# A change to a kernel

A Trainium2 kernel in raw Bass. Each change is traced through the code before it is run; then its result is given, and at the end why.

## The inputs

From the reference program:

~~~python
kernel_name = 'mk_seq_preln_d2_jaxref_r4_8d7461'
~~~

The reference program's inputs, by name, type and shape:

~~~text
L0_attn_X: float32 [8, 512, 256]
L0_attn_w_G: float32 [8, 4, 256]
L0_attn_b_G: float32 [8, 4]
L0_attn_w_K: float32 [8, 64, 256]
L0_attn_w_V: float32 [8, 64, 256]
L0_attn_w_Q: float32 [8, 64, 256]
L0_attn_w_O: float32 [512, 256]
L0_attn_init_K_rec: float32 [4, 32, 64]
L0_attn_init_V_rec: float32 [4, 32, 64]
L0_ffn_ln1_weight: float32 [256]
L0_ffn_ln1_bias: float32 [256]
L0_ffn_ln2_weight: float32 [256]
L0_ffn_ln2_bias: float32 [256]
L0_ffn_qkv_weight: float32 [384, 256]
L0_ffn_proj_weight: float32 [256, 256]
L0_ffn_router_weight: float32 [256, 8]
L0_ffn_moe_w1: float32 [8, 256, 512]
L0_ffn_moe_w2: float32 [8, 512, 256]
L1_attn_WQ: float32 [16, 16, 256]
L1_attn_WK: float32 [16, 16, 256]
L1_attn_WV: float32 [16, 16, 256]
L1_attn_WO: float32 [256, 256]
L1_attn_gamma: float32 [256]
L1_attn_beta: float32 [256]
L1_ffn_w_gate: int32 [768, 256]
L1_ffn_w_up: int32 [768, 256]
L1_ffn_w_down: int32 [256, 768]
~~~

## The kernel

This version passes the check below. Parts that the changes do not touch are left out, as marked.

~~~python
from contextlib import ExitStack
import numpy as np
import concourse.bass as bass
from concourse import mybir
F32 = mybir.dt.float32
BF16 = mybir.dt.bfloat16
F16 = mybir.dt.float16
I32 = mybir.dt.int32
U32 = mybir.dt.uint32
ALU = mybir.AluOpType
ACT = mybir.ActivationFunctionType
AX = mybir.AxisListType
P = 128
NB, T, D = 8, 512, 256
NT = NB * T // P
TS = T // P
KC = D // P
# ... lines 18 to 24 left out
QKVW = NKV * (QG + 2) * HD
# ... lines 26 to 35 left out
    def __init__(self, eng, sem, base=0):
        self.eng, self.sem, self.base, self.n = eng, sem, base, 0
    def step(self, ins):
        self.n += 1
        ins.then_inc(self.sem, 1)
        self.eng.wait_ge(self.sem, self.base + self.n)
# ... lines 42 to 47 left out
def pass_gate(k, eng):
    eng.sem_inc(k.gates_passed, 1)
# ... lines 50 to 53 left out
    def sb(self, ctx, name, shape, dt=F32):
        return ctx.enter_context(self.nc.sbuf_tensor(name, shape, dt))
    def ps(self, ctx, name, shape, dt=F32):
        return ctx.enter_context(self.nc.psum_tensor(name, shape, dt))
    def sem(self, ctx, name):
        s = ctx.enter_context(self.nc.semaphore(name))
        if ctx is self.stage:
            self.stage_sems.append(s)
        return s
# ... lines 63 to 67 left out
def build(nc, a, out):
    k = Kernel(nc, a, out)
    with ExitStack() as ctx:
# ... lines 71 to 74 left out
        k.ident = k.sb(ctx, "ident", [P, P])
# ... lines 76 to 93 left out
        with ExitStack() as c2:
            k.HS = k.sb(c2, "HS", [P, NT, D])
# ... lines 96 to 150 left out
def setup(k, following):
    nc, a = k.nc, k.a
    with ExitStack() as ctx:
# ... lines 154 to 159 left out
        def _(sp):
            load_x(k, sp, 0)
            sp.dma_start(k.ident[:, :], a["ident"]).then_inc(const, 16)
# ... lines 163 to 190 left out
def recurrence(k, w, following):
# ... lines 192 to 196 left out
    with ExitStack() as ctx:
# ... lines 198 to 206 left out
        AT = k.sb(ctx, "AT", [P, 2, E0, P])
# ... lines 208 to 264 left out
            def step(i, s, has):
                if has(1):
                    stored(Tile(i, s, 1))
                if has(0):
                    deal(Tile(i, s, 0))
# ... lines 270 to 280 left out
        def _(pool):
# ... lines 282 to 297 left out
            def opened_at(c):
                pool.wait_ge(at_evac, c.t + 1 + 1)
                pool.wait_ge(scan_done, c.t + 1)
                nc.gpsimd.tensor_tensor(seed[:, c.x, :, :], firsts(AT[:, c.x, :, :]), ikv[:, :, c.u * NG:(c.u + 1) * NG],
# ... lines 302 to 304 left out
                nc.gpsimd.tensor_tensor(firsts(AT[:, c.x, :, :]), none, none, ALU.mult).then_inc(opened, 1)
            def step(i, s, has):
                if has(-1):
                    spread(Tile(i, s, -1))
                if has(0):
                    opened_at(Tile(i, s, 0))
                if isinstance(i, int) and i * TS + s in roots_at:
                    for n in roots_at[i * TS + s]:
                        roots(n)
# ... lines 314 to 316 left out
        def _(pe):
            pe.sem_inc(c_ready, 2)
            for _ in range(10):
                pe.matmul(psA[:, 0, :], k.ident[:, :], k.ident[:, :], start=True, stop=True)
            def turned(c):
                pe.wait_ge(xn_ready, c.t + 1)
                pe.wait_ge(t_evac, c.t)
                for h in range(KC):
                    mm = pe.transpose(psT[:, h, :], XN[:, c.x, h * P:(h + 1) * P], k.ident[:, :])
# ... lines 326 to 345 left out
            def decays_turned(c):
                pe.wait_ge(a_made, c.t + 1)
                pe.wait_ge(at_evac, c.t + 1)
                for e in range(E0):
                    mm = pe.transpose(psA[:, e, :], bc(A[:, c.x, e:e + 1], [P, P]), k.ident[:, :])
                mm.then_inc(a_ready, 1)
            def step(i, s, has):
                if has(0):
                    keys_values(Tile(i, s, 0))
                if has(1):
                    turned(Tile(i, s, 1))
                if has(-2):
                    sums(Tile(i, s, -2))
                if has(0):
                    decays_turned(Tile(i, s, 0))
            stream(pe, step)
        @block.scalar
        def _(act):
            act.sem_inc(kv_evac, NP)
            act.sem_inc(at_evac, 1)
            def kept(c, n):
# ... lines 367 to 370 left out
                nc.scalar.copy(KV[:, c.x, h0:h1, 0:P],
                               psKV[n][:, 0:(h1 - h0) * P].rearrange("p (h d) -> p h d", d=P)).then_inc(kv_evac, 1)
            def turned(c):
                act.wait_ge(t_ready, c.t + 1)
                act.wait_ge(xt_stored[c.u], c.i * 16 + 16)
                nc.scalar.copy(XT[:, c.u, :, :], psT).then_inc(t_evac, 1)
# ... lines 377 to 379 left out
            def decays(c):
                act.wait_ge(a_ready, c.t + 1)
                act.wait_ge(scan_done, c.t + 1)
                nc.scalar.activation(AT[:, c.x, :, :], psA[:, :, :], ACT.Relu).then_inc(at_evac, 1)
            def step(i, s, has):
                if has(0):
                    exponential(Tile(i, s, 0))
                    for n in range(NP):
                        kept(Tile(i, s, 0), n)
                if has(1):
                    turned(Tile(i, s, 1))
                if has(0):
                    decays(Tile(i, s, 0))
            stream(act, step)
        @block.vector
        def _(dve):
# ... lines 396 to 433 left out
            def scan(c):
# ... lines 435 to 439 left out
                for e in range(E0):
                    out = k.Rec[:, bass.ds(c.i, 1), L0 + c.u * P:L0 + (c.u + 1) * P, e].rearrange("p a t -> p (a t)")
                    scan = nc.vector.tensor_tensor_scan(out, AT[:, c.x, e, :], psC[c.x][:, e, :], 0.0, ALU.mult, ALU.add)
                scan.then_inc(scan_done, 1)
            def step(i, s, has):
                if has(0):
                    gate_sums(Tile(i, s, 0))
                if has(2):
                    if not isinstance(i, int) and s == TS - 2:
                        dve.wait_ge(x_root, len(groups))
                    normed(Tile(i, s, 2))
                if has(0):
                    gates(Tile(i, s, 0))
                if has(-2):
                    scan(Tile(i, s, -2))
                t = i * TS + s if isinstance(i, int) else None
                if t == -1:
                    measured(groups[1])
                    statistics(1)
                if t in (0, 1, 2):
                    measured(range(2 * TS * (t + 1), 2 * TS * (t + 2)))
                if t == TS - 1:
                    statistics(2)
            stream(dve, step)
def window_attention(k, w):
# ... lines 465 to 478 left out
    with ExitStack() as ctx:
# ... lines 480 to 535 left out
        def _(pool):
# ... lines 537 to 546 left out
            def fetch_next(t):
                pool.wait_ge(b_ready, t * MADE + (LAST_V + 1 - MADE))
                pool.wait_ge(masked, t)
                pass_gate(k, pool)
                fetch(t)
            def cover_next(t):
                pool.wait_ge(r_ready, t + 1)
                pass_gate(k, pool)
# ... lines 555 to 560 left out
            def step(j, s, late):
                if b1 := lagging(j, s, late, 1):
                    normed(b1)
                if late < 0 or not isinstance(j, int) or j < NB // 2 - 1:
                    b = At(j, s, 0)
                    if late >= 0 and b.q == NQ - 3:
                        fetch_next(b.t + 2)
                    if late >= 0 and b.q == NQ - 1:
                        pool.wait_ge(n_done, b.g)
                        cover_next(b.t + 2)
# ... lines 571 to 579 left out
        def _(pe):
# ... lines 581 to 585 left out
            def make(t, n, bank=psB, banks=1):
# ... lines 587 to 594 left out
                else:
                    pe.wait_ge(r_ready, t + 1)
                    for q in range(4 * part, min(4 * part + 4, NQ + 1)):
                        mm = pe.transpose(bank[:, q % 4 * P:(q % 4 + 1) * P],
                                          R[:, q * QB:(q + 1) * QB, :].rearrange("d t e -> d (t e)"), k.ident[:, :])
                mm.then_inc(b_ready, 1)
            def scores(b):
# ... lines 602 to 605 left out
                pass_gate(k, pe)
# ... lines 607 to 612 left out
            def transposes(b):
# ... lines 614 to 616 left out
                for n in range(2 * KEYS // P):
                    mm = pe.transpose(psP[b.q % 2][:, n, :], both[:, n * P:(n + 1) * P], k.ident[:, :])
# ... lines 619 to 636 left out
            def step(j, s, late):
                if late >= 0:
                    b = At(j, s, 0)
                    scores(b)
                if b2 := lagging(j, s, late, 2):
                    transposes(b2)
                if b3 := lagging(j, s, late, 3):
                    values(b3)
                b4 = lagging(j, s, late, 4)
                if b4 and b4.q % 4 == 3:
                    project(b4, 0)
                b5 = lagging(j, s, late, 5)
                if b5 and b5.q % 4 == 3:
                    project(b5, 1)
                if late >= 0 and b.q in made_at and b.following:
                    make(b.t + 1, order.index(made_at[b.q]))
# ... lines 653 to 656 left out
        def _(act):
# ... lines 658 to 660 left out
            def made(t, r, n, bank=psB):
                what, part = order[n]
                act.wait_ge(b_ready, t * MADE + n + 1)
                if what == "Q":
                    pair, half = part // 2, part % 2
                    for x in range(2):
                        ins = nc.scalar.copy(QT[r][0:DK, half * NQ:(half + 1) * NQ, 2 * pair + x, :],
                                             bank[x * DK:(x + 1) * DK, 0:T // 2].rearrange("d (b t) -> d b t", b=NQ))
                else:
                    w = min(4, NQ + 1 - 4 * part)
                    ins = nc.scalar.copy(V[r][:, 4 * part:4 * part + w, :],
# ... lines 672 to 680 left out
            def turned(b):
                act.wait_ge(o_ready, b.g + 1 + 2)
                act.wait_ge(z_ready, b.t * TS + b.q // 4 + 1)
                nc.scalar.copy(YT[:, :, b.q * QB:(b.q + 1) * QB],
                               psO[b.q % 2][:, 0:P].rearrange("p (h t) -> p h t", h=4)).then_inc(y_evac, 1)
            def step(j, s, late):
                if late >= 0:
                    b = At(j, s, 0)
                    exponentials(b)
                if b3 := lagging(j, s, late, 3):
                    turned(b3)
                if late >= 0 and b.q in made_at and b.following:
                    made(b.t + 1, 1 - b.r, order.index(made_at[b.q]))
# ... lines 694 to 697 left out
        def _(dve):
# ... lines 699 to 724 left out
            def add(b):
# ... lines 726 to 730 left out
                pass_gate(k, dve)
                nc.vector.bn_stats(k.BST[:, bass.ds(n, 1), :].rearrange("p a c -> p (a c)"), x).then_inc(z_added, 1)
            def step(j, s, late):
                if b1 := lagging(j, s, late, 1):
                    inverted(b1)
                if late >= 0:
                    maxima(At(j, s, 0))
                if b2 := lagging(j, s, late, 2):
                    turned(b2)
                b6 = lagging(j, s, late, 6)
                if b6 and b6.q % 4 == 3:
                    add(b6)
            turns(dve, step, 6)
def position_attention(k):
    nc, a = k.nc, k.a
    S = NB
    G = 4
    def units(rows):
        return [(s, t, min(t + G, s + 1)) for s in rows for t in range(0, s + 1, G)]
    own_rows_s, own_rows_v = (S - 1,), (S - 1,)
    score_units = units([s for s in range(S) if s not in own_rows_s])
    value_units = units([s for s in range(S) if s not in own_rows_v])
    own_scores, own_values = units(own_rows_s), units(own_rows_v)
    NU = len(score_units)
    NO = len(own_values)
    assert NU == len(value_units) == 10 and NO == len(own_scores) == 2
    parts = ((0, S // 2, S // 2), (S // 2, S, S))
    NI = TS * S
    EARLY, FIRST = 16, 20
    with ExitStack() as ctx:
        k.open_stage(ctx)
        wqkv = k.sb(ctx, "wqkv", [P, KC, QKVW])
        lnqw, lnqb = k.sb(ctx, "ln1w", [P, KC]), k.sb(ctx, "ln1b", [P, KC])
        xmean, xvar, xtmp = k.sb(ctx, "x_mean", [P, NT]), k.sb(ctx, "x_var", [P, NT]), k.sb(ctx, "x_tmp", [P, NT])
        roots = k.sb(ctx, "x_roots", [P, 2, NT])
        shifts = k.sb(ctx, "x_shifts", [P, 2, NT])
        XQ = k.sb(ctx, "q_XN", [P, 4, D])
        XQT = k.sb(ctx, "q_XT", [P, 2, KC, P])
        wp = k.sb(ctx, "wp", [P, KC, D])
        wr = k.sb(ctx, "wr", [P, KC, NE])
        lnw, lnb = k.sb(ctx, "rl_w", [P, KC]), k.sb(ctx, "rl_b", [P, KC])
        sc = k.sb(ctx, "sc", [P, S, S, NH])
        PRs = k.sb(ctx, "a_PR", [P, 2, S, S, NH])
        mx = k.sb(ctx, "a_mx", [P, S, NH])
        prodS = k.sb(ctx, "prodS", [P, 3, G, D])
        prodV = k.sb(ctx, "prodV", [P, 3, G, D])
        ownS = k.sb(ctx, "ownS", [P, G, D])
        ownV = k.sb(ctx, "ownV", [P, NO, G, D])
        AT = k.sb(ctx, "o_AT", [P, 2, KC, P])
        mean, var = k.sb(ctx, "o_mean", [P, S]), k.sb(ctx, "o_var", [P, S])
        tmp, rstd = k.sb(ctx, "o_tmp", [P, S]), k.sb(ctx, "o_rstd", [P, S])
        shift = k.sb(ctx, "o_shift", [P, S])
        scaled = k.sem(ctx, "a_scaled")
        spare = k.sb(ctx, "o_spare", [P, 1])
        XN = k.sb(ctx, "o_XN", [P, 4, D])
        XT = k.sb(ctx, "o_XT", [P, 2, KC, P])
        psA = [k.ps(ctx, f"o_psA{s}", [P, KC, P]) for s in range(2)]
        psH = [k.ps(ctx, f"o_psH{s}", [P, QKVW]) for s in range(2)]
        psQ = k.ps(ctx, "q_psQ", [P, QKVW])
        psT = [k.ps(ctx, f"o_psT{s}", [P, KC, P]) for s in range(2)]
        psL = k.ps(ctx, "o_psL", [P, S, NE])
        weights, steps = k.sem(ctx, "a_weights"), k.sem(ctx, "a_steps")
        s_made, s_summed = k.sem(ctx, "a_s_made"), k.sem(ctx, "a_s_summed")
        sub_ready, exp_ready, p_ready = k.sem(ctx, "a_sub"), k.sem(ctx, "a_exp"), k.sem(ctx, "a_p")
        v_made, v_used = k.sem(ctx, "a_v_made"), k.sem(ctx, "a_v_used")
        own_made, own_used = k.sem(ctx, "a_own_made"), k.sem(ctx, "a_own_used")
        a_evac = k.sem(ctx, "a_a_evac")
        h_ready, h_added = k.sem(ctx, "a_h_ready"), k.sem(ctx, "a_h_added")
        var_ready, root = k.sem(ctx, "a_var_ready"), k.sem(ctx, "a_root")
        xn_ready, t_ready, t_evac = k.sem(ctx, "a_xn_ready"), k.sem(ctx, "a_t_ready"), k.sem(ctx, "a_t_evac")
        l_ready, l_copied = k.sem(ctx, "a_l_ready"), k.sem(ctx, "a_l_copied")
        best_found = k.sem(ctx, "a_best_found")
        q_weights, x_steps, x_var_ready = k.sem(ctx, "q_weights"), k.sem(ctx, "x_steps"), k.sem(ctx, "x_var_ready")
        x_root, x_scaled = k.sem(ctx, "x_root"), k.sem(ctx, "x_scaled")
# ... lines 805 to 810 stand in the diff
        def turns(eng, turn):
            turn(0, True, False, False)
            turn(1, True, True, False)
            for i in range(2, TS):
                turn(i, True, True, True)
            turn(TS, False, True, True)
            turn(TS + 1, False, False, True)
        def token_tile(m):
            return m // S + m % S * TS
        def q_bank(m):
            return (psQ, psH[0], psH[1])[m % 3] if m < EARLY else psQ
        def micro_steps(i, s):
            if i == 0:
                return range(FIRST) if s == 0 else ()
            if i == 1:
                return range(FIRST + 2 * s, min(FIRST + 2 * s + 2, NI + 2))
            return ()
        def row(s, bt):
            return k.QKV[:, bass.ds(bt + s * TS, 1), :].rearrange("p a (g c) -> p (a g) c", g=NKV)
        def fwd(x):
            return x.rearrange("p (g j d) -> p g j d", g=NKV, j=QG)
        def score_product(eng, dst, bt, s, t):
            q = row(s, bt)[:, :, 0:QG * HD].rearrange("p g (j d) -> p g j d", j=QG)
            kk = row(t, bt)[:, :, QG * HD:QG * HD + HD].unsqueeze(2)
            return eng.tensor_tensor(fwd(dst), q, bc(kk, [P, NKV, QG, HD]), ALU.mult)
        def value_product(eng, dst, bt, s, t):
            v = row(t, bt)[:, :, QG * HD + HD:].unsqueeze(2)
            p = PRs[:, bt % 2, s, t, :].rearrange("p (g j) -> p g j", g=NKV).unsqueeze(3)
            return eng.tensor_tensor(fwd(dst), bc(p, [P, NKV, QG, HD]), bc(v, [P, NKV, QG, HD]), ALU.mult)
        @block.sync
        def _(sp):
            sp.dma_start(wqkv[:, :, :], a["qkv1"].rearrange("(k p) n -> p k n", p=P)).then_inc(q_weights, 16)
            sp.dma_start(lnqw[:, :], a["ln1w"]).then_inc(q_weights, 16)
            sp.dma_start(lnqb[:, :], a["ln1b"]).then_inc(q_weights, 16)
            sp.dma_start(wp[:, :, :], a["proj"].rearrange("(k p) n -> p k n", p=P)).then_inc(weights, 16)
            sp.dma_start(wr[:, :, :], a["router"].rearrange("(k p) n -> p k n", p=P)).then_inc(weights, 16)
            sp.dma_start(lnw[:, :], a["ln2w"]).then_inc(weights, 16)
            sp.dma_start(lnb[:, :], a["ln2b"]).then_inc(weights, 16)
            for x in range(4):
                sp.sem_inc(row_stored[x], 16)
            with sp.Fori(0, TS) as j:
                for s in range(S):
                    sp.wait_ge(xn_ready, j * S + s + 1)
                    sp.dma_start(k.rows_dram[bass.ds(j * P + s * T, P), :], XN[:, s % 4, :]).then_inc(row_stored[s % 4], 16)
            for x in range(4):
                sp.wait_ge(row_stored[x], 16 + 16 * TS * S // 4)
        @block.gpsimd
        def _(pool):
            k.clear_finished()
            def turn(i, entering, leaving, last):
                for m in range(NU + 1):
                    if entering and m < NU:
                        s, t0, t1 = score_units[m]
                        pool.wait_ge(q_copied, i * S + s + 1)
                        pool.wait_ge(s_summed, i * NU + m + 1)
                        pass_gate(k, pool)
                        for t in range(t0, t1):
                            ins = score_product(nc.gpsimd, prodS[:, (i * NU + m) % 3, t - t0, :], i, s, t)
                        ins.then_inc(s_made, 1)
                    n = m - 1
                    if leaving and n >= 0:
                        s, t0, t1 = value_units[n]
                        pool.wait_ge(p_ready, (i - 1) * 2 + (1 if s < S // 2 else 2))
                        pool.wait_ge(v_used, i * NU - NU + n + 1)
                        pass_gate(k, pool)
                        for t in range(t0, t1):
                            ins = value_product(nc.gpsimd, prodV[:, ((i - 1) * NU + n) % 3, t - t0, :], i - 1, s, t)
                        ins.then_inc(v_made, 1)
            turns(pool, turn)
        @block.tensor
        def _(pe):
            pe.sem_inc(v_used, 3)
            pe.sem_inc(own_used, NO)
            for _ in range(14):
                pe.matmul(psA[0][:, 0, :], k.ident[:, :], k.ident[:, :], start=True, stop=True)
            pe.wait_ge(q_weights, 48)
            def turned_in(m):
                if m < EARLY:
                    pe.wait_ge(xq_by_dve, m + 1)
                else:
                    pe.wait_ge(xq_by_act, m - EARLY + 1)
                if m >= 2:
                    pe.wait_ge(qt_evac, (m - 1) * KC)
                for c in range(KC):
                    mm = pe.transpose(psT[m % 2][:, c, :], XQ[:, m % 4, c * P:(c + 1) * P], k.ident[:, :])
                mm.then_inc(qt_ready, 1)
            def projected_in(m):
                pe.wait_ge(qt_evac, (m + 1) * KC)
                if m >= EARLY:
                    pe.wait_ge(q_copied, m)
                elif m >= 3:
                    pe.wait_ge(q_copied, m - 2)
                for c in range(KC):
                    mm = pe.matmul(q_bank(m)[:, :], XQT[:, m % 2, c, :], wqkv[:, c, :], start=(c == 0), stop=(c == KC - 1))
                mm.then_inc(q_ready, 1)
            def attended(j, s):
                pe.wait_ge(a_evac, j * S + s + 1)
                own = s in own_rows_v
                us = own_values if own else value_units
                for n, (s_, t0, t1) in enumerate(us):
                    if s_ != s:
                        continue
                    pe.wait_ge(own_made if own else v_made, j * len(us) + n + 1)
                    src = ownV[:, n, :, :] if own else prodV[:, (j * NU + n) % 3, :, :]
                    w = t1 - t0
                    if j == TS - 1 and not own:
                        pe.wait_ge(v_folded, n + 1)
                        w = (w + 1) // 2
                    for t in range(w):
                        for c in range(KC):
                            mm = pe.matmul(psA[s % 2][:, c, :], src[:, t, c * P:(c + 1) * P], k.ident[:, :],
                                           start=(t0 + t == 0 and c == 0), stop=(t1 == s + 1 and t == w - 1 and c == KC - 1),
                                           skip_group_check=True)
# ... lines 924 to 932 stand in the diff
                pe.wait_ge(t_evac, (j * S + s) * KC + KC)
                for c in range(KC):
                    mm = pe.transpose(psT[s % 2][:, c, :], XN[:, s % 4, c * P:(c + 1) * P], k.ident[:, :])
                mm.then_inc(t_ready, 1)
            def logits(j, s):
                pe.wait_ge(t_evac, (j * S + s) * KC + KC + 2 * KC)
                if s == 0:
                    pe.wait_ge(l_copied, j + 1)
                for c in range(KC):
                    mm = pe.matmul(psL[:, s, :], XT[:, s % 2, c, :], wr[:, c, :],
                                   start=(s == 0 and c == 0), stop=(s == S - 1 and c == KC - 1), skip_group_check=True)
                mm.then_inc(l_ready, 1)
            def turn(i, entering, leaving, last):
                if i == 1:
                    pe.wait_ge(weights, 64)
                    pe.wait_ge(q_copied, EARLY)
                for s in range(S + 4):
                    for m in micro_steps(i, s):
                        if m < NI:
                            turned_in(m)
                        if 1 <= m <= NI:
                            projected_in(m - 1)
                    if leaving and s < S:
                        attended(i - 1, s)
                    if leaving and 1 <= s <= S:
                        project(i - 1, s - 1)
                    if last and 3 <= s < S + 3:
                        turned(i - 2, s - 3)
                    if last and s >= 4:
                        logits(i - 2, s - 4)
            turns(pe, turn)
        @block.scalar
        def _(act):
# ... lines 966 to 971 stand in the diff
            act.wait_ge(q_weights, 48)
            def normed_in(m):
                t = token_tile(m)
                act.wait_ge(x_scaled, 2)
                act.wait_ge(qt_ready, m - 3)
                nc.scalar.activation(XQ[:, m % 4, :], k.X[:, t, :], ACT.Identity, bias=shifts[:, 1, t:t + 1],
                                     scale=roots[:, 1, t:t + 1]).then_inc(xq_by_act, 1)
            def turned_in(m):
                act.wait_ge(qt_ready, m + 1)
                if m >= 2:
                    act.wait_ge(q_ready, m - 1)
                for c in range(KC):
                    nc.scalar.activation(XQT[:, m % 2, c, :], psT[m % 2][:, c, :], ACT.Identity, bias=lnqb[:, c:c + 1],
                                         scale=lnqw[:, c:c + 1]).then_inc(qt_evac, 1)
            def copied(m):
                act.wait_ge(q_ready, m + 1)
                nc.scalar.copy(k.QKV[:, token_tile(m), :], q_bank(m)[:, :]).then_inc(q_copied, 1)
            def exponential(i, part):
                s0, s1, t1 = parts[part]
                act.wait_ge(sub_ready, i * 2 + part + 1)
                x = PRs[:, i % 2, s0:s1, 0:t1, :].rearrange("p s t h -> p s (t h)")
                nc.scalar.activation(x, x, ACT.Exp, scale=0.25).then_inc(exp_ready, 1)
            def residual(j, s):
                t = j + s * TS
# ... lines 996 to 1001 stand in the diff
                act.wait_ge(row_stored[s % 4], j * 32 + (s // 4 * 16 + 16))
                hs = k.HS[:, bass.ds(j + s * TS, 1), :].rearrange("p a c -> p (a c)")
                nc.scalar.activation(XN[:, s % 4, :], hs, ACT.Identity, bias=shift[:, s:s + 1],
                                     scale=rstd[:, s:s + 1]).then_inc(xn_ready, 1)
            def turn(i, entering, leaving, last):
                if i == 1:
                    act.wait_ge(weights, 64)
                if last:
                    act.wait_ge(var_ready, i - 1)
                    nc.scalar.activation(var[:, :], var[:, :], ACT.Sqrt).then_inc(root, 1)
                for s in range(S + 3):
                    if last and s < S:
                        normed(i - 2, s)
                    if entering and i and s == 3:
                        exponential(i, 0)
                    for m in micro_steps(i, s):
                        if i == 0 and m == 13:
                            exponential(i, 0)
                        if EARLY <= m < NI:
                            normed_in(m)
                        if 1 <= m <= NI:
                            turned_in(m - 1)
                        if m >= 2:
                            copied(m - 2)
                    if leaving and s < S:
                        residual(i - 1, s)
                    if entering and s == S - 2:
                        exponential(i, 1)
                    if leaving and s < S:
                        j, own = i - 1, s in own_rows_v
                        n = sum(s_ <= s for s_, _, _ in (own_values if own else value_units))
# ... lines 1033 to 1038 stand in the diff
                        act.wait_ge(l_ready, j * S + s2 + 1)
                        for c in range(KC):
                            nc.scalar.activation(XT[:, s2 % 2, c, :], psT[s2 % 2][:, c, :], ACT.Identity,
                                                 bias=lnb[:, c:c + 1], scale=lnw[:, c:c + 1]).then_inc(t_evac, 1)
                if last:
                    act.wait_ge(l_ready, j * S + S + 2)
                    nc.scalar.copy(k.LG[:, :, bass.ds(j, 1), :].rearrange("p s a e -> p s (a e)"),
                                   psL[:, :, :]).then_inc(l_copied, 1)
            turns(act, turn)
# ... lines 1048 to 1054 stand in the diff
            def by_t(x, part):
                s0, s1, t1 = parts[part]
                return x[:, s0:s1, 0:t1, :].rearrange("p s t h -> p s h t")
            def each(part):
                s0, s1, t1 = parts[part]
                return mx[:, s0:s1, :], [P, s1 - s0, NH, t1]
            def summed(src, s, t0, t1):
                return nc.vector.tensor_reduce(sc[:, s, t0:t1, :], src[:, 0:t1 - t0, :].rearrange(
                    "p t (h d) -> p t h d", d=HD), AX.X, ALU.add)
            def own_score(i, n, ch):
                s, t0, t1 = own_scores[n]
                dve.wait_ge(q_copied, i * S + S)
                for t in range(t0, t1):
                    m = ch.mark(score_product(nc.vector, ownS[:, t - t0, :], i, s, t))
                ch.after(m)
                ch.step(summed(ownS, s, t0, t1))
            def own_value(j, n):
                s, t0, t1 = own_values[n]
                dve.wait_ge(own_used, j * NO + n + 1)
                pass_gate(k, dve)
                for t in range(t0, t1):
                    ins = value_product(nc.vector, ownV[:, n, t - t0, :], j, s, t)
                ins.then_inc(own_made, 1)
            def folded(j, n):
                s, t0, t1 = value_units[n]
# ... lines 1080 to 1085 stand in the diff
                    nc.vector.tensor_tensor(x[:, 0:w - kept, :], x[:, 0:w - kept, :], x[:, kept:w, :],
                                            ALU.add).then_inc(v_folded, 1)
            def probabilities(j, part, ch):
                PR = PRs[:, j % 2, :, :, :]
                row, shape = each(part)
                dve.wait_ge(exp_ready, j * 2 + part + 1)
                ch.step(nc.vector.tensor_reduce(row, by_t(PR, part), AX.X, ALU.add))
                ch.step(nc.vector.reciprocal(row, row))
                nc.vector.tensor_tensor(by_t(PR, part), by_t(PR, part), bc(row.unsqueeze(3), shape),
                                        ALU.mult).then_inc(p_ready, 1)
                dve.wait_ge(p_ready, j * 2 + part + 1)
            def maxima(i, part, ch):
                PR = PRs[:, i % 2, :, :, :]
                row, shape = each(part)
                dve.wait_ge(s_summed, i * NU + (4 if part == 0 else NU) + 3)
                ch.step(nc.vector.tensor_reduce(row, by_t(sc, part), AX.X, ALU.max))
                if i >= 2:
                    dve.wait_ge(v_made, (i - 1) * NU)
                    dve.wait_ge(own_made, (i - 1) * NO)
                nc.vector.tensor_tensor(by_t(PR, part), by_t(sc, part), bc(row.unsqueeze(3), shape),
# ... lines 1106 to 1119 stand in the diff
                dve.wait_ge(root, j + 1)
                dve.wait_ge(xn_ready, j * S) if not (isinstance(j, int) and j == 0) else None
                ch.step(nc.vector.reciprocal(rstd[:, :], var[:, :]))
                nc.vector.scalar_tensor_tensor(shift[:, :], mean[:, :], -1.0, rstd[:, :], ALU.mult, ALU.mult).then_inc(scaled, 1)
            def chosen(n):
                if n == 0:
                    dve.wait_ge(l_copied, TS - 1 + 1)
                for m in range(n * (TS - 1), (n + 1) * (TS - 1)):
                    t = m // (TS - 1) * TS + m % (TS - 1)
                    nc.vector.max(k.best[:, t, :], k.LG[:, t // TS, t % TS, :]).then_inc(best_found, 1)
                dve.wait_ge(best_found, (n + 1) * (TS - 1))
# ... lines 1131 to 1137 stand in the diff
            def turn(i, entering, leaving, last):
                before = ENTER * min(i, TS) + LEAVE * max(i - 1, 0) if isinstance(i, int) else i * (ENTER + LEAVE) - LEAVE
                before = before + (i - 2) * LAST if last else before
                ch = Chain(dve, steps, before + 1)
                for n in range(NU):
                    if entering:
                        s, t0, t1 = score_units[n]
                        dve.wait_ge(s_made, i * NU + n + 1)
                        summed(prodS[:, (i * NU + n) % 3, :, :], s, t0, t1).then_inc(s_summed, 1)
                        if i == 0 and n < EARLY - S:
                            normed_in(S + n)
                        own_at = own_score_at if i else own_score_first
                        if n in own_at:
                            own_score(i, own_at[n], ch)
                    if leaving and n == 0:
                        probabilities(i - 1, 1, ch)
                    if last and n == 0:
                        for s in (S - 4, S - 3):
                            add(i - 2, s, ch)
                    if last and n == 1:
                        for s in (S - 2, S - 1):
                            add(i - 2, s, ch)
                    if last and n == 2:
                        statistics(i - 2, ch)
                    if entering and n == 3:
                        maxima(i, 0, ch)
                    if entering and n == 7:
                        probabilities(i, 0, ch)
                    if leaving and n in own_value_at:
                        own_value(i - 1, own_value_at[n])
                    if last and not leaving and n >= 2:
                        chosen(n - 2)
                    if leaving and not entering:
                        folded(i - 1, n)
                    if leaving and n in add_at:
                        add(i - 1, add_at[n], ch)
                if entering:
                    maxima(i, 1, ch)
                assert ch.n == ENTER * entering + LEAVE * leaving + LAST * last, ch.n
            def normed_in(m):
                t = token_tile(m)
                if m >= 4:
                    dve.wait_ge(qt_ready, m - 3)
                nc.vector.tensor_scalar(XQ[:, m % 4, :], k.X[:, t, :], xmean[:, t:t + 1], roots[:, 1, t:t + 1],
                                        ALU.subtract, ALU.mult).then_inc(xq_by_dve, 1)
            def double_norm():
                ch = Chain(dve, x_steps)
                me, mo, ve, vo = k.BST[:, :, 1], k.BST[:, :, 4], k.BST[:, :, 2], k.BST[:, :, 5]
                m1 = ch.mark(nc.vector.tensor_tensor(xtmp[:, :], me, mo, ALU.subtract))
                m2 = ch.mark(nc.vector.tensor_tensor(xvar[:, :], ve, vo, ALU.add))
                m3 = ch.mark(nc.vector.tensor_tensor(xmean[:, :], me, mo, ALU.add))
                ch.after(m1)
                m4 = ch.mark(nc.vector.tensor_tensor(xtmp[:, :], xtmp[:, :], xtmp[:, :], ALU.mult))
                ch.after(m3)
                ch.mark(nc.vector.tensor_scalar(xmean[:, :], xmean[:, :], 0.5, None, ALU.mult))
                ch.after(m4)
                ch.step(nc.vector.scalar_tensor_tensor(xvar[:, :], xtmp[:, :], D / 4.0, xvar[:, :], ALU.mult, ALU.add))
                nc.vector.tensor_scalar(roots[:, 1, :], xvar[:, :], (1.0 + EPS) / D, EPS * EPS, ALU.mult,
                                        ALU.add).then_inc(x_var_ready, 1)
# ... lines 1197 to 1209 left out
def route(k, following, next_w):
# ... lines 1211 to 1214 left out
    with ExitStack() as ctx:
        k.open_stage(ctx)
        before = k.sb(ctx, "before", [P, P])
# ... lines 1218 to 1250 left out
        def warm(pe, times):
            for n in range(times):
                pe.matmul(psW[:, :], before[:, :], k.ident[:, :], start=True, stop=True)
# ... lines 1254 to 1386 left out
def experts(k, weights):
    nc, a = k.nc, k.a
    CH = 2 * P
    NCH = CAP // CH
    with ExitStack() as ctx:
# ... lines 1392 to 1399 left out
        psH = [[k.ps(ctx, f"e_psH{s}{h}", [P, 2, CH]) for h in range(2)] for s in range(2)]
# ... lines 1401 to 1405 left out
        h_ready, h_done = k.sem(ctx, "e_h_ready"), k.sem(ctx, "e_h_done")
# ... lines 1407 to 1428 left out
        def _(pool):
            assert NE == NB
            for g in range(NE * NCH):
# ... lines 1432 to 1437 left out
                if g % NCH == NCH - 1:
                    i = g // NCH
                    x = k.X[:, i * TS:(i + 1) * TS, :]
                    nc.gpsimd.tensor_tensor(x, x, k.HS[:, i * TS:(i + 1) * TS, :], ALU.add)
        @block.tensor
        def _(pe):
            pe.sem_inc(y_ready, N)
            pe.sem_inc(x_ready, 2)
            for n in range(24):
                pe.matmul(psX[:, 0, 0:P], k.ident[:, :], k.ident[:, :], start=True, stop=True)
            def turn(i, c):
                pe.wait_ge(x_loaded[c % 2], i * (32 * N // 2) + 32 * (c // 2 + 1))
                pe.wait_ge(x_evac, (i * N + c) * 2 + 2)
                for j in range(2):
                    for kc in range(KC):
                        mm = pe.transpose(psX[:, kc, j * P:(j + 1) * P], XE[:, c % 2, j, kc * P:(kc + 1) * P], k.ident[:, :])
                mm.then_inc(x_ready, 1)
            def hidden(i, c):
# ... lines 1456 to 1459 left out
                for half in range(2):
                    pe.wait_ge(h_done, (i * N + c) * 2 + half + 1)
                    for m in range(2):
                        for kc in range(KC):
                            f = (half * 2 + m) * P
                            mm = pe.matmul(psH[c % 2][half][:, m, :], w1[:, s, kc, f:f + P], XT[:, c % 2, kc, :],
                                           start=(m == 0 and kc == 0), stop=(m == 1 and kc == KC - 1), skip_group_check=True)
                    mm.then_inc(h_ready, 1)
# ... lines 1468 to 1485 left out
        def _(act):
# ... lines 1487 to 1493 left out
            for g in range(ALL):
                act.wait_ge(y_ready, g + 1 + N - 2)
                for half in range(2):
                    act.wait_ge(h_ready, g * 2 + half + 1)
                    nc.scalar.activation(HT[:, g % 2, 2 * half:2 * half + 2, :], psH[g % 2][half][:, :, :],
# ... lines 1499 to 1559 left out
def retention_swiglu(k, w):
# ... lines 1561 to 1563 left out
    with ExitStack() as ctx:
# ... lines 1565 to 1632 left out
        FIRST, LAST = -3, NT + 4
        def stream(eng, step):
# ... lines 1635 to 1641 left out
            for g in range(NT - TS, LAST):
# ... lines 1643 to 1660 left out
        def _(pe):
            pe.wait_ge(weights, 16 * 10)
            for n in range(44):
                pe.matmul(psK[:, 0, 0, :], causal[:, :], k.ident[:, :], start=True, stop=True)
# ... lines 1665 to 1676 left out
            def turn(x, f):
                if x:
                    pe.wait_ge(xn_ready, x.g + 1)
                    for h in range(KC):
                        mm = pe.transpose(psK[:, 0, h, :], XN[:, x.x, h * P:(h + 1) * P], k.ident[:, :])
                if f:
                    pe.wait_ge(fn_ready, f.g + 1)
                    for h in range(KC):
                        mm = pe.transpose(psK[:, 1, h, :], FN[:, f.x, h * P:(h + 1) * P], k.ident[:, :])
# ... lines 1686 to 1693 left out
            def inverses_turned(c):
                pe.wait_ge(inv_spread, c.g + 1)
                pe.wait_ge(st_done, c.g + 3)
                for h in range(KC):
                    heads = spread[:, h * (P // DH):(h + 1) * (P // DH), :].rearrange("p h d -> p (h d)")
                    mm = pe.transpose(psInv[:, h, :], heads, k.ident[:, :])
# ... lines 1700 to 1743 left out
            def turn_qk(c):
                pe.wait_ge(rot_ready, c.g + 2)
                for h in range(KC):
                    pe.transpose(psK[:, 0, h, :], Kr[:, c.s, h * P:(h + 1) * P], k.ident[:, :])
                for h in range(KC):
                    mm = pe.transpose(psK[:, 1, h, :], Qr[:, h * P:(h + 1) * P], k.ident[:, :])
# ... lines 1750 to 1770 left out
            def step(i, s, has):
                new, one, two, three = Chunk(i, s, 0), Chunk(i, s, -1), Chunk(i, s, -2), Chunk(i, s, -3)
                if has(-1):
                    scores(one, has(-4))
                if has(1) or has(-3):
                    if has(0) and not has(-1):
                        pe.wait_ge(tr_evac, turned_by(new.g - 1))
                    turn(Chunk(i, s, 1) if has(1) else None, three if has(-3) else None)
                if has(0):
                    project_qk(new, has(-4))
                if has(-2):
                    inverses_turned(two)
                if has(-3):
                    gate_up(three, 0, one if has(-1) else None)
                if has(-1):
                    from_state(one, two if has(-2) else None)
                    from_chunk(one)
                if has(-2):
                    out(two, has(-3))
                if has(-1) and not one.ends:
                    to_state(one)
                if has(0):
                    pe.wait_ge(tr_evac, turned_by(new.g)) if has(1) or has(-3) else None
                    turn_qk(new)
                if has(-3):
                    gate_up(three, 1, one if has(-1) else None)
                if has(-1):
                    variances(one, new if has(0) else None)
                if has(0):
                    project_v(new, two if has(-2) else None)
                if has(-3):
                    down(three, one if has(-1) else None)
            stream(pe, step)
        @block.scalar
        def _(act):
            nc.scalar.activation(SG[:, 1, 0:1], k.ident[:, 0:1], ACT.Silu).then_inc(sg_done, 2)
# ... lines 1807 to 1809 left out
            def turned(g, x, f):
                act.wait_ge(tr_ready, turned_by(g))
                if x:
                    ins = nc.scalar.copy(XT[:, x.x, :, :], psK[:, 0, :, :])
                if f:
                    ins = nc.scalar.copy(FT[:, :, :], psK[:, 1, :, :])
# ... lines 1816 to 1825 left out
            def result_read(c):
                act.wait_ge(r_ready, c.g + 1)
                nc.scalar.copy(R[:, c.x, :, :], psR).then_inc(r_read, 1)
            def keys_turned(c):
# ... lines 1830 to 1833 left out
                nc.scalar.copy(QT[:, c.x, :, :], psK[:, 1, :, :]).then_inc(x_evac, 1)
            def values(c):
                act.wait_ge(v_ready, c.g + 1)
                nc.scalar.copy(V[:, c.x, :], psV).then_inc(v_evac, 1)
                act.wait_ge(v_evac, c.g + 1)
                for par in range(2):
                    def side(x):
                        return x.rearrange("p (g h d) -> p g h d", h=2, d=DH)[:, :, par, :]
                    ins = nc.scalar.copy(side(Vpar[par][:, c.x, :]), side(V[:, c.x, :]))
                ins.then_inc(vpar_ready, 1)
            def inverse_spread(c):
                act.wait_ge(inverse_done, c.g + 1)
                nc.scalar.copy(spread[:, :, :], bc(inv[:, :].unsqueeze(2), [P, H1, DH])).then_inc(inv_spread, 1)
            def step(i, s, has):
                new, one, two, three = Chunk(i, s, 0), Chunk(i, s, -1), Chunk(i, s, -2), Chunk(i, s, -3)
                if has(1) or has(-3):
                    turned(new.g, Chunk(i, s, 1) if has(1) else None, three if has(-3) else None)
                if has(-2):
                    scaled(two)
                if has(-3):
                    gates(three, 0)
                if has(-1):
                    result_read(one)
                if has(0):
                    keys_turned(new)
                if has(-3):
                    gates(three, 1)
                if has(0):
                    values(new)
                if has(-1):
                    inverse_spread(one)
            stream(act, step)
        @block.gpsimd
        def _(pool):
# ... lines 1868 to 1871 left out
            def gathered(c):
# ... lines 1873 to 1881 left out
                pass_gate(k, pool)
# ... lines 1883 to 1905 left out
            def step(i, s, has):
                if has(3):
                    gathered(Chunk(i, s, 3))
                if isinstance(i, int) and i * TS + s == -2:
                    nc.gpsimd.memset(mhalves[:, :], -0.5).then_inc(stat_set, 1)
                    pool.wait_ge(stat_set, 2)
                if has(0):
                    rotated(Chunk(i, s, 0))
                if has(-1):
                    squared(Chunk(i, s, -1))
                if has(2) or has(-2):
                    row_roots(i * TS + s)
                if isinstance(i, int) and i * TS + s == -2:
                    rest_of_opening()
                if has(-1):
                    group_roots(Chunk(i, s, -1))
            stream(pool, step)
        @block.vector
        def _(dve):
# ... lines 1925 to 1976 left out
            def measured(c, which, counted):
                nc.vector.bn_stats(bst[:, which, :], row(k.X, c.g)).then_inc(bst_done, 1)
                dve.wait_ge(bst_done, counted)
                pass_gate(k, dve)
                return nc.vector.bn_aggr(stat[:, which, :], bst[:, which:which + 1, :])
            def added(c):
# ... lines 1983 to 1985 left out
                pass_gate(k, dve)
# ... lines 1987 to 2010 left out
            def step(i, s, has):
                new, one, two, three = Chunk(i, s, 0), Chunk(i, s, -1), Chunk(i, s, -2), Chunk(i, s, -3)
                next_two = Chunk(i, s, 2)
                measures, _ = counted(i, s, has)
                g = i * TS + s
                if has(-4):
                    down_added(Chunk(i, s, -4))
                if has(-1):
                    for r in range(4):
                        mask(one, r)
                if has(-2):
                    result(two)
                if has(0):
                    rotate(new)
                if has(-3):
                    hidden(three, 0)
                if has(2):
                    arrived(next_two, 0)
                    arrived(next_two, 1)
                if has(-2):
                    added(two)
                    measures += 1
                    ins = measured(two, 1, measures)
                if has(-1):
                    carry_on(one)
                if has(2):
                    dve.wait_ge(rows_used, next_two.g + 1 + 2)
                    pass_gate(k, dve)
                    measures += 1
                    ins = measured(next_two, 0, measures)
                if has(2) or has(-2):
                    ins.then_inc(stat_step, 1)
                    dve.wait_ge(stat_step, g + 3)
                    nc.vector.tensor_scalar(spread_of[:, :], stat[:, :, 1], EPS, None, ALU.add).then_inc(var_ready, 1)
                if has(-3):
                    hidden(three, 1)
                if has(-1):
                    variances_read(one)
                if has(2) or has(-2):
                    dve.wait_ge(ln_root, g + 3)
                if has(-2):
                    norm(two, 1, FN, fn_ready)
                if has(2):
                    norm(next_two, 0, XN, xn_ready)
            stream(dve, step)
def lay_out(x):
# ... lines 2057 to 2065 left out
    c["ident"] = np.eye(P, dtype=np.float32)
# ... lines 2067 to 2129 left out
~~~

## The check

Each version is built for the chip and then run in the instruction-level simulator with its race detector on. The run must end, and the outputs must be finite and agree with the reference within bounds. A version can fail by a data race, a semaphore race, a deadlock, NaN or inf, wrong values, a read of memory that it has not written, or a refusal by the build. The simulator fills memory that was never written with NaN and refuses most reads of bytes that still belong to an earlier tile. The race detector takes semaphore waits and drains, with what follows from them, as order. Queue order serves between TensorE's matmuls and transposes, except in the row-tile case below; on another engine it does not order a compute instruction's write after an earlier compute instruction's read, whatever the distance. It also counts as data races, when nothing orders them, two engines on one PSUM bank and 32-partition quadrant, reads included; two matmuls from different row tiles of one tiling mode into one bank and quadrant; and two Pool instructions in which different Q7 cores both read or both write the same 16 partitions, the cores being counted from each operand's start partition. A wait on an engine's compute instruction covers its earlier compute instructions. Most reads of SBUF or PSUM bytes last written under another tensor's name are refused, padding included.

## Change 1, to the kernel above

~~~diff
--- before.py
+++ after.py
@@ -805,6 +805,7 @@
         xq_by_dve, xq_by_act = k.sem(ctx, "q_xn_by_dve"), k.sem(ctx, "q_xn_by_act")
         qt_ready, qt_evac = k.sem(ctx, "q_t_ready"), k.sem(ctx, "q_t_evac")
         q_ready, q_copied = k.sem(ctx, "q_ready"), k.sem(ctx, "q_copied")
+        h_copied = k.sem(ctx, "a_h_copied")
         hs_made, v_folded = k.sem(ctx, "a_hs_made"), k.sem(ctx, "a_v_folded")
         row_stored = [k.sem(ctx, f"a_row_stored{x}") for x in range(4)]
         block = ctx.enter_context(nc.Block())
@@ -924,9 +925,11 @@
                     mm.then_inc(own_used if own else v_used, 1)
             def project(j, s):
                 pe.wait_ge(a_evac, j * S + s + 1 + 2)
-                pe.wait_ge(h_added, j * S + s + 1)
+                pe.wait_ge(h_copied, j * S + s + 1)
+                pe.wait_ge(hs_made, j * S + s + 1)
+                pe.matmul(psH[s % 2][:, 0:D], k.ident[:, :], k.HS[:, j + s * TS, :], start=True, stop=False)
                 for c in range(KC):
-                    mm = pe.matmul(psH[s % 2][:, 0:D], AT[:, s % 2, c, :], wp[:, c, :], start=(c == 0), stop=(c == KC - 1))
+                    mm = pe.matmul(psH[s % 2][:, 0:D], AT[:, s % 2, c, :], wp[:, c, :], start=False, stop=(c == KC - 1))
                 mm.then_inc(h_ready, 1)
             def turned(j, s):
                 pe.wait_ge(xn_ready, j * S + s + 1)
@@ -966,6 +969,7 @@
             act.sem_inc(a_evac, 2)
             act.sem_inc(t_evac, 2 * KC)
             act.sem_inc(l_copied, 1)
+            act.sem_inc(h_copied, 2)
             act.wait_ge(x_var_ready, 2)
             nc.scalar.activation(roots[:, :, :], roots[:, :, :], ACT.Sqrt).then_inc(x_root, 1)
             nc.scalar.activation(spare[:, :], k.mhalf[:, 0:1], ACT.Exp)
@@ -996,6 +1000,9 @@
                 act.wait_ge(x_scaled, 2)
                 nc.scalar.activation(k.HS[:, t, :], k.X[:, t, :], ACT.Identity, bias=shifts[:, 0, t:t + 1],
                                      scale=roots[:, 0, t:t + 1]).then_inc(hs_made, 1)
+            def summed_copied(j, s):
+                act.wait_ge(h_ready, j * S + s + 1 + 2)
+                nc.scalar.copy(k.HS[:, j + s * TS, :], psH[s % 2][:, 0:D]).then_inc(h_copied, 1)
             def normed(j, s):
                 act.wait_ge(scaled, j + 1)
                 act.wait_ge(t_ready, j * S + s + 1)
@@ -1033,6 +1040,8 @@
                         act.wait_ge(own_used if own else v_used, j * (NO if own else NU) + n + (NO if own else 3))
                         act.wait_ge(h_ready, j * S + s + 1)
                         nc.scalar.copy(AT[:, s % 2, :, :], psA[s % 2][:, :, :]).then_inc(a_evac, 1)
+                    if leaving and 1 <= s <= S:
+                        summed_copied(i - 1, s - 1)
                     if last and s >= 3:
                         j, s2 = i - 2, s - 3
                         act.wait_ge(t_ready, j * S + s2 + 1 + 4)
@@ -1048,7 +1057,6 @@
         @block.vector
         def _(dve):
             dve.sem_inc(s_summed, 3)
-            dve.sem_inc(h_added, 2)
             dve.sem_inc(h_ready, 2)
             dve.sem_inc(t_ready, 4)
             dve.sem_inc(l_ready, 2)
@@ -1080,6 +1088,8 @@
                 w, kept = t1 - t0, (t1 - t0 + 1) // 2
                 x = prodV[:, (j * NU + n) % 3, :, :]
                 dve.wait_ge(v_made, j * NU + n + 1)
+                if n >= 1:
+                    dve.wait_ge(v_folded, n)
                 if w == 1:
                     dve.sem_inc(v_folded, 1)
                 else:
@@ -1106,14 +1116,11 @@
                                         ALU.subtract).then_inc(sub_ready, 1)
                 dve.wait_ge(sub_ready, i * 2 + part + 1)
             def add(j, s, ch):
-                dve.wait_ge(h_ready, j * S + s + 1 + 2)
+                dve.wait_ge(h_copied, j * S + s + 1 + 2)
                 hs = k.HS[:, bass.ds(j + s * TS, 1), :].rearrange("p a c -> p (a c)")
-                dve.wait_ge(hs_made, j * S + s + 1)
-                ch.step(nc.vector.tensor_tensor(hs, hs, psH[s % 2][:, 0:D], ALU.add))
-                pass_gate(k, dve)
                 nc.vector.bn_stats(k.BST[:, bass.ds(j + s * TS, 1), :].rearrange("p a c -> p (a c)"), hs).then_inc(h_added, 1)
             def statistics(j, ch):
-                dve.wait_ge(h_added, j * S + S + 2)
+                dve.wait_ge(h_added, j * S + S)
                 bst = k.BST[:, :, :].rearrange("p (s t) w -> p s t w", t=TS)[:, :, bass.ds(j, 1), :].rearrange(
                     "p s a w -> p s (a w)")
                 stats_steps(nc, ch, bst, mean[:, :], var[:, :], tmp[:, :], var_ready)
@@ -1131,7 +1138,7 @@
                 for m in range(n * (TS - 1), (n + 1) * (TS - 1)):
                     t = m // (TS - 1) * TS + m % (TS - 1)
                     nc.vector.max_index(k.bidx[:, t, :], k.best[:, t, :], k.LG[:, t // TS, t % TS, :])
-            ENTER, LEAVE, LAST = S + NO + 2 + 2, S - 4 + 2, 4 + 6 + 1
+            ENTER, LEAVE, LAST = S + NO + 2 + 2, 2, 6 + 1
             own_score_at, own_value_at = {1: 0, 4: 1}, {2: 0, 6: 1}
             own_score_first = {8: 0, 9: 1}
             add_at = {4: 0, 5: 1, 6: 2, 7: 3}
~~~

### Trace

1. Hunks in order.
 - Semaphores: adds `h_copied`.
 - PE `project`: waits `h_copied` and `hs_made` in place of `h_added`, adds an identity matmul of a `k.HS` row into `psH[s % 2][:, 0:D]` with `start=True`; the `wp` matmuls become `start=False`.
 - ACT preamble: `h_copied` +2.
 - ACT: new `summed_copied`, psH to `k.HS`, increments `h_copied`.
 - ACT `turn`: calls it for 1 <= s <= S.
 - DVE preamble: the +2 on `h_added` goes.
 - DVE `folded`: waits `v_folded` >= n when n >= 1.
 - DVE `add`: keeps only `bn_stats`, after `h_copied`; `statistics` waits `j * S + S`.
 - Constants: LEAVE becomes 2, LAST becomes 7.

2. Operands. T=512 and P=128 give TS=4, S=8, NI=32. `turns` is Python-unrolled on PE, ACT and DVE, so `j + s * TS` is an integer and `k.HS[:, j + s * TS, :]` is [128, 256] F32. `k.ident` is [128, 128] F32. The output is 256 fp32, 1 KiB, inside one bank. The product `ident.T @ HS` is HS itself. ACT copies fp32 PSUM to fp32 SBUF. All are legal.

3. Accumulation. The Trainium skill's PSUM page says a `first_mm` matmul clears the bank's bits and overwrites, and later ones add. The identity matmul covers columns 0:256 and all 128 partitions, and the two `wp` matmuls cover the same. Could another group open in that bank between them? PE runs the three back to back, so no. The result is HS + AT·wp, what `tensor_tensor` on DVE used to form.

4. `h_copied` counts, with g = j*8+s. PE waits g+1. For g=0 it needs 1, met by the preamble's 2. For g=2 it needs 3 = 2 + copy 0; for g=31 it needs 32 = 2 + 30 copies, so copy 29 is done. The bank `psH[g % 2]` was last read by copy g-2, which is exactly covered. DVE `add` waits g+3 = 2 + (g+1), so copy g itself is done. Preamble and copies come from the same engine, and copy 0 depends on PE's project(0), which waits for the preamble, so the increments cannot be confused.

5. `h_ready` as seen by ACT. The +2 comes from DVE, while `summed_copied` is on ACT and waits g+3. Could PE increments stand in for the DVE one? ACT's AT copy for g=0 waits `h_ready` >= 1, and PE project(0) needs that AT copy through `a_evac` >= 3. Only DVE's increment can meet the first wait, so ACT is ordered after it before any `summed_copied`. After that g+3 means project g.

6. HS row accesses. ACT `residual` writes and increments `hs_made`; PE waits `hs_made` >= g+1 and reads; `mm.then_inc(h_ready, 1)` follows; ACT copy waits it and overwrites. Write, read and write are chained. `bn_stats` reads after `h_copied`. `normed` reads after `scaled`, which follows `statistics`, which waits `h_added` >= j*8+8. With no preamble that is all bn_stats through tile j. No reader is left unordered.

7. psH in the first phase. `q_bank` uses psH for m < 16, read by ACT `copied`. PE at i == 1 does `pe.wait_ge(q_copied, EARLY)`, before any project. Closed.

8. Deadlock on ACT and PE. At ACT step s: residual(s), AT copy (s), then summed_copied(s-1). PE step s: attended(s), project(s-1), then turned and logits. project(s-1) needs AT copy s-1 (ACT step s-1), copy s-3 (ACT step s-2) and residual s-1 (ACT step s-1). All precede ACT's wait.
 At s=8 with `last`, PE must first pass step 7's logits(3), which needs XT evacuation 3, done in ACT step 6. The i=1 micro steps at ACT step s come before the copies and need only PE work at the same step's start. No cycle there.

9. Deadlock with DVE. add(i-1, 3) at n=7 now needs ACT step 4, after AT copy 4, which needs value units 4 and 5. Pool makes unit 5 at m=6, after score 6, which needs sums 0 to 3; DVE has these. ACT step 3 first takes exponential(i,0), fed by maxima at n=3. exponential(i,1) sits at ACT step 6, beyond what n=7 needs. Tiles 4 to 7 are added at n=0 and n=1 of the next turn, after maxima(i,1).
 In turn 4 unit n is folded before the add at that n: n=7 has folded 0 to 7, and only 0 to 5 are needed. ACT's normed in step 4 needs statistics from n=2. Closed.

10. Chain counts. Leaving: `probabilities` steps twice (reduce, reciprocal), and adds step zero times: 2. Last: six in `statistics` (the old LAST was 4 adds + 6 + 1) and one reciprocal: 7. The `before` formula uses the same constants, so the assert and the `steps` bases agree.

11. Waits lost with the add's `ch.step`. Each ordered earlier DVE work. Which pairs leaned on it? `shift` reads `mean`, and the next `statistics` writes `mean`. In turns 2 and 3, `maxima` at n=3 has a `ch.step` after it. In turn 4 there is no entering; statistics runs at n=2, folded(2) follows it with w=3, so it is a real `tensor_tensor`, and fold 3 waits `v_folded` >= 3, which covers the earlier read. Turn 5's write is then ordered.
 BST: `double_norm`'s reads precede later waited steps, before any new `bn_stats`. `sc`, `mx` and `ownS` rest on `s_summed`, `sub_ready` and their own steps.

12. PE's lost view of DVE through `h_added`. Its operands rest on direct waits, `v_folded`, `own_made`, `a_evac` and `xn_ready` among them. `rstd` and `shift` rewrites wait `xn_ready`, and `var` is handed back through `root`. Nothing printed relied on `h_added` alone.

13. `folded`. Fold 0 has w=1 and does a `sem_inc`; fold 4's unit has w=4 and fold 5's w=1. For fold 5 the sequencer increment could run ahead of fold 4's engine increment, but the new wait for 5 stops that. Folding occurs only in turn 4, so n counts from zero. No self-wait exceeds the increments already issued.

14. `pass_gate` before `bn_stats` is gone; it only increments `gates_passed`. Its consumers, if any, are in left-out lines, so nothing is concluded from it. One more semaphore is small against the 256 on the core, of which some are reserved, and no memory is added.

15. Weighing. The riskiest new access is ACT's overwrite of a `k.HS` row that PE is reading as a moving operand; `act.wait_ge(h_ready, j * S + s + 1 + 2)` closes it. The lost same-engine waits on DVE are the second risk, closed by the `v_folded` wait and maxima's steps. The forecast is a pass, with slight doubt over the removed gate.

Verdict before the run: it passes the check (chance of passing: 84 in 100).

### Result

The version passed the check. It also gave the right result on a Trainium2 chip.

## Why change 1 passed

A near version failed with a semaphore race:

~~~text
SemaphoreRace: DVE (I-10536) increments semaphore 202:a_v_folded from 5 to 6 and is not ordered after PE (I-9110)'s wait for it >= 4, which can be met by DVE (I-10530) (incremented it to 4) and also by this update: on hardware the wait may pass after either.
~~~

From that version to this one:

~~~diff
--- before.py
+++ after.py
@@ -1089,4 +1089,6 @@
                 x = prodV[:, (j * NU + n) % 3, :, :]
                 dve.wait_ge(v_made, j * NU + n + 1)
+                if n >= 1:
+                    dve.wait_ge(v_folded, n)
                 if w == 1:
                     dve.sem_inc(v_folded, 1)
~~~

The place most easily broken is `folded` in the turn that leaves without entering. Units 0 and 5 have one product each (`w == 1`), so each is counted by `dve.sem_inc(v_folded, 1)`, while the others count by an engine instruction's `.then_inc(v_folded, 1)`. The increment from 5 to 6 is unit 5's; the one to 4 is unit 3's. PE's wait for 4 is `pe.wait_ge(v_folded, n + 1)` at n = 3.

In the kernel before the change, `add` at n = 4 stood between fold 4 and unit 5. Its `ch.step` waited for a DVE instruction issued after folds 3 and 4, and such a wait covers earlier ones. The change takes that step out, and `add` now waits only on `h_copied`.

Without the new line, unit 5's increment could arrive while fold 3 was unfinished and make up the count of 4. PE could then read an unfolded `prodV`; the message reports exactly this pair. Here `dve.wait_ge(v_folded, n)` requires 5 before unit 5's increment, so folds 0 to 4 have counted first.

The rule that an increment which a wait did not count, but which could also meet it, must be ordered after that wait or after the increments it counted comes from the message and the two results. The Trainium skill's PSUM page gives the ground: a sequencer-only instruction waits for prior ones to be dispatched, not completed.

The trace in hindsight. Step 13 decided it: it found unit 5's sequencer increment able to pass fold 4's engine increment, and the new wait for 5 that stops it. The message shows the same increment against PE's wait for 4, so fold 3 was exposed too. Step 15 put the `k.HS` overwrite first and this risk second, though the near run failed on `v_folded`. Step 11 partly rested on `stats_steps`, whose body is left out, and step 14 left the consumers of `gates_passed` open; the passing run reported no fault at either.

To carry over. When an edit removes a same-engine completion wait, check each later `sem_inc` on that engine that shares a semaphore with engine-attached increments, and find the wait that still holds it behind them or behind the wait that counts them.
